# A change to a kernel

A Trainium2 kernel in raw Bass. Each change is traced through the code before it is run; then its result is given, and at the end why.

## The inputs

From the reference program:

~~~python
kernel_name = 'mk_gps_d2_gnn_r16_dc8b11'
~~~

The reference program's inputs, by name, type and shape:

~~~text
x: float32 [6250, 256]
src: int32 [106250]
dst: int32 [106250]
edge_attr_4: float32 [106250, 4]
edge_attr_8: float32 [106250, 8]
node_vec1: float32 [6250, 1]
L0_gnn_W: float32 [256, 256]
L0_gnn_att_src: float32 [4, 64]
L0_gnn_att_dst: float32 [4, 64]
L0_gnn_bias: float32 [256]
L0_mix_w_qkv: float32 [256, 768]
L0_mix_b_qkv: float32 [768]
L0_mix_kln_g: float32 [32]
L0_mix_kln_b: float32 [32]
L0_mix_vln_g: float32 [32]
L0_mix_vln_b: float32 [32]
L0_mix_w1: float32 [256, 256]
L0_mix_b1: float32 [256]
L0_mix_w2: float32 [256, 256]
L0_mix_b2: float32 [256]
L0_ffn_Wr: float32 [256, 8]
L0_ffn_br: float32 [8]
L0_ffn_W1: float32 [8, 256, 512]
L0_ffn_b1: float32 [8, 512]
L0_ffn_W2: float32 [8, 512, 256]
L0_ffn_b2: float32 [8, 256]
L0_ffn_gamma: float32 [256]
L0_ffn_beta: float32 [256]
L1_gnn_sc_w0: float32 [64, 64]
L1_gnn_sc_w1: float32 [64, 64]
L1_gnn_lin1_w0: float32 [64, 64]
L1_gnn_lin1_w1: float32 [64, 64]
L1_gnn_fc_w1: float32 [8, 64]
L1_gnn_fc_w2: float32 [64, 256]
L1_gnn_lin2_w00: float32 [64, 64]
L1_gnn_lin2_w01: float32 [64, 64]
L1_gnn_lin2_w10: float32 [64, 64]
L1_gnn_lin2_w11: float32 [64, 64]
L1_mix_Wqkv: float32 [1536, 256]
L1_mix_Wout: float32 [256, 512]
L1_mix_bout: float32 [256]
L1_ffn_attention_mask: float32 [8, 1, 1, 256]
L1_ffn_wr: float32 [256, 1]
L1_ffn_br: float32 [1]
L1_ffn_w1: float32 [256, 1024]
L1_ffn_b1: float32 [1024]
L1_ffn_w2: float32 [1024, 256]
L1_ffn_b2: float32 [256]
~~~

## The kernel

This version passes the check below. Parts that the changes do not touch are left out, as marked.

~~~python
from contextlib import ExitStack, contextmanager
import concourse.bass as bass
from concourse import mybir
F32 = mybir.dt.float32
I32 = mybir.dt.int32
BF16 = mybir.dt.bfloat16
U32 = mybir.dt.uint32
U16 = mybir.dt.uint16
ALU = mybir.AluOpType
ACT = mybir.ActivationFunctionType
AX = mybir.AxisListType
N = 6250
C = 256
R = 125
# ... lines 15 to 18 left out
P = 128
GT = 5
GE = P * GT
FULL = E // GE
GROUPS = FULL + 1
TAIL = (E - FULL * GE) // GT
ETILES = GROUPS * GT
SLOTS = 6
AHEAD = 3
W = 64
# ... lines 29 to 32 left out
H0, D0 = 4, 64
# ... lines 34 to 72 left out
def blocks(eng, body):
    for u in range(SLOTS):
        body(u, u, u, u, None)
    with eng.Fori(1, CHUNKS + 1) as k:
        for r in range(SLOTS):
            body(k * SLOTS + r, r, SLOTS, SLOTS * CHUNKS + SLOTS - 1, k)
    for u in range(SLOTS * (CHUNKS + 1), GROUPS):
        body(u, u % SLOTS, u, u, None)
# ... lines 81 to 115 left out
        last = nc.vector.tensor_scalar(xn[:, t, :], x[:, t, :], rn[:, t, 0:1], rn[:, t, 1:2], ALU.mult, ALU.add)
    return last
def front0(env, acc, den, iota, adst_all):
    nc, a, sem, ident, ones, stats = (env[k] for k in ("nc", "a", "sem", "ident", "ones", "stats"))
# ... lines 120 to 123 left out
    with ExitStack() as ctx:
        sb = lambda n, s, d=F32: ctx.enter_context(nc.sbuf_tensor("f0_" + n, s, d))
        pb = lambda n, s: ctx.enter_context(nc.psum_tensor("f0_" + n, s, F32))
# ... lines 127 to 142 left out
        grow, sp_ = sb("grow", [1, GROUPS]), sb("sp", [1, GROUPS])
# ... lines 144 to 146 left out
        pT, pH, pR = pb("pT", [128, 2, 512]), pb("pH", [128, 2, 512]), pb("pR", [P, 512])
# ... lines 148 to 155 left out
        with nc.Block() as block:
# ... lines 157 to 234 left out
            def _(v):
                def fold():
                    v.wait_ge(s_w, 48)
                    for i in range(2):
# ... lines 239 to 241 left out
                        for k in range(2):
                            nc.vector.tensor_reduce(wga[:, k, C + 4 * i:C + 4 * i + 4],
                                                    tmp[:, k, :].rearrange("p (h c) -> p h c", h=H0), AX.X, ALU.add)
# ... lines 245 to 247 left out
                def floats():
# ... lines 249 to 255 left out
                    for i, op in enumerate((ALU.min, ALU.max)):
                        nc.vector.tensor_reduce(gm[:, :, i], stf[:, :, :], AX.X, op)
                        nc.vector.tensor_reduce(gmt[:, i:i + 1], tailF[:, :], AX.X, op)
                    v.drain()
                    for i in range(2):
                        for b in range(NB):
                            last = nc.vector.tensor_scalar(gdiag[:, i, b, :], ident[0:QB, 0:QB], gm[:, b, i:i + 1], None, ALU.mult)
                    last.then_inc(s_mm, 1)
                def relative():
# ... lines 265 to 267 left out
                    nc.vector.tensor_copy(grow[:, :], pR[0:1, 0:GROUPS])
                    nc.vector.tensor_copy(baseI[:, 0:GROUPS], pR[0:1, 0:GROUPS])
                    v.drain()
                    nc.vector.tensor_tensor(out=sp_[:, :], in0=pR[0:1, GROUPS:2 * GROUPS], in1=grow[:, :], op=ALU.subtract)
                    v.drain()
                    nc.vector.tensor_reduce(spanI[:, :], sp_[:, :], AX.X, ALU.max)
                    nc.vector.tensor_tensor(out=dstRel[:, 0:ETILES].rearrange("p (g j) -> p g j", j=GT),
                                            in0=dstT[:, :].rearrange("p (g j) -> p g j", j=GT),
                                            in1=pR[:, 0:GROUPS].unsqueeze(2).broadcast_to([P, GROUPS, GT]), op=ALU.subtract)
# ... lines 277 to 356 left out
            def _(pe):
                def transposes(u, s, lo):
# ... lines 359 to 361 left out
                    for k in range(2):
                        for t in range(2):
                            last = nc.tensor.transpose(pT[:, s, k * CH + t * R:k * CH + t * R + R],
                                                       xn[:, s, t, 128 * k:128 * k + 128], ident[0:R, 0:R])
# ... lines 366 to 375 left out
                def ranges():
                    pe.wait_ge(s_mm, 1)
                    for i in range(2):
                        to = pR[:, GROUPS * i:GROUPS * i + GROUPS]
                        nc.tensor.matmul(to[:, 0:FULL], ones[0:QB, :], gdiag[:, i, :, :].rearrange("q b n -> q (b n)"),
                                         start=True, stop=True)
                        last = nc.tensor.matmul(to[:, FULL:GROUPS], ones[0:1, :], gmt[:, i:i + 1], start=True, stop=True)
# ... lines 383 to 411 left out
        out=out, in0=iota.unsqueeze(1).broadcast_to([P, GT, W]),
        in1=env["dstRel"][:, bass.ds(g * GT, GT)].unsqueeze(2).broadcast_to([P, GT, W]), op=ALU.is_equal)
def component_columns(t, k, h):
    n = 2 * k + h
    return t[:, 0:64] if n == 0 else t[:, 63 + n:252 + n + 1:3]
def edges0(env, acc, den, pI, adst_all):
    nc, a, sem, ident, ones = (env[k] for k in ("nc", "a", "sem", "ident", "ones"))
    srcI, baseI, g0, g0b = env["srcI"], env["baseI"], env["g0"], env["g0b"]
    pself = env["pself"]
    HD = 32
    LATE = SLOTS * (CHUNKS + 1)
    KEYS = [LATE + i for i in (2, 3, 6, 7, 8, 9)]
    with ExitStack() as ctx:
        sb = lambda n, s, d=F32: ctx.enter_context(nc.sbuf_tensor("e0_" + n, s, d))
        pb = lambda n, s: ctx.enter_context(nc.psum_tensor("e0_" + n, s, F32))
        ix = sb("ix", [P, SLOTS, GT], I32)
        rows = sb("rows", [P, SLOTS, GT, TAB0])
        dw = sb("dw", [W, SLOTS, 3 * H0], BF16)
        identB = sb("identB", [128, 128], BF16)
        oh = sb("oh", [P, SLOTS, GT, W], BF16)
        ohT = sb("ohT", [W, 2, GT, P], BF16)
        ee = sb("ee", [P, 6, GT, H0])
        lg = sb("lg", [P, GT, H0])
        p = sb("p", [P, 3, GT, H0])
        pp = sb("pp", [P, 3, GT, D0], BF16)
        left = sb("left", [P, GT, H0])
        ohp = sb("ohp", [P, 3, GT, H0, W])
        wkv = env["wkv0"][:, :].rearrange("p (k n) -> p k n", k=3)
        xk = sb("xk", [128, 2, CH])
        sq = sb("sq", [R, 2 * C])
        kvb = sb("kvb", [R, 2 * C])
        ss, sd, ri = (sb(n, [R, 2, 16]) for n in ("ss", "sd", "ri"))
# ... lines 444 to 450 stand in the diff
        eq = pI[:, W:W + GT * W].rearrange("p (j n) -> p j n", n=W)
        s_row = env["s_rows"][0:GT]
        s_dw = [sem(f"e0_dw{i}") for i in range(SLOTS)]
        s_ix, s_oh, s_T, s_ohT, s_E, s_lg, s_ed, s_p, s_ohp, s_acc, s_add = (
            sem("e0_" + n) for n in ("ix", "oh", "T", "ohT", "E", "logits", "exponents", "p", "weighted", "acc", "added"))
        s_xk, s_kv, s_sq, s_ss, s_sd, s_kvn, s_ks = (
            sem("kv_" + n) for n in ("x", "products", "squares", "sums", "deviations", "normalized", "added"))
        s_eq = sem("e0_equal")
        s_qw, s_wq, s_ld = sem("kv_weights"), sem("kv_prepared"), sem("ahead_inputs")
        s_bp, s_kvb, s_pb = sem("kv_bias_product"), sem("kv_bias_copied"), sem("kv_bias_placed")
        wqkv = sb("wqkv", [128, 3, 3 * C])
        cm = sb("cm", [128, 3, 8])
        amax, am1, amr, amb = sb("amax", [R, H0]), sb("am1", [H0, 1]), sb("amr", [1, H0]), sb("amb", [128, H0])
        dtab, g_ = sb("dtab", [R, TILES, H0]), sb("g_", [R, TILES, H0])
        w1 = sb("w1", [128, 2, C])
        b1c, bqc, gv = (sb(n, [128, 2]) for n in ("b1c", "bqc", "gv"))
        gk = sb("gk", [128, 2, HD])
        wk1 = env["wk1"][:, :].rearrange("p (b n) -> p b n", b=2)
        turned1 = sb("turned1", [128, 2, 512])
        centre = sb("centre", [128, 128])
        ksum, sv = sb("ksum", [128, 2]), sb("sv", [128, 2])
        wqT = env["wkv0"][:, 0:2 * C].rearrange("p (g n) -> p g n", g=2)
        wq = env["wkv0"][:, 2 * C:4 * C].rearrange("p (k n) -> p k n", k=2)
        m1 = wqkv[:, 0, 0:2 * C].rearrange("p (g n) -> p g n", g=2)
        kdiag, dcol = (wqkv[:, 1, C * i:C * i + C].rearrange("p (g n) -> p g n", g=2) for i in range(2))
        sA, kvT = (wqkv[:, 2, C * i:C * i + C].rearrange("p (g n) -> p g n", g=2) for i in range(2))
        s_fw = sem("fold_weights")
        s_f = {k: sem("fold_" + k) for k in ("wq", "qt", "qtc", "kd", "d", "dc", "kvT", "m", "mc", "g", "gc")}
        blank = sb("blank", [8 * T1, T1 // 2 * P])
        s_blank, s_zd, s_ew, s_kw, s_wo, s_t1, s_tc1 = (
            sem("ahead_" + n) for n in ("blank", "zeros", "weights", "key_weights", "out_weights", "turned", "copied"))
        s_td1 = [sem(f"ahead_stored{i}") for i in range(2)]
        s_am, s_amT, s_am1, s_amr, s_amrc, s_amb, s_gb = (
            sem("tab_" + n) for n in ("max", "T", "max1", "row", "row_copied", "broadcast", "self"))
        def one_pass():
            with nc.Block() as block:
                @block.gpsimd
                def _(pool):
                    def step(g, s, lo, hi, k):
                        at = ix[:, s, :] if k is not None else srcI[:, g * GT:g * GT + GT]
                        if k is not None:
                            pool.wait_ge(s_ix, g - SLOTS + 1)
                        if lo >= SLOTS:
                            hold(pool, s_acc, g - SLOTS + 1)
                        for j in range(GT):
# ... lines 496 to 498 left out
                            nc.gpsimd.indirect_dma_start(
                                out=rows[:, s, j, :], out_offset=None, in_=env["tab0"],
                                in_offset=bass.IndirectOffsetOnAxis(ap=at[:, j:j + 1], axis=0))\
# ... lines 502 to 504 left out
                def _(sp):
# ... lines 506 to 561 left out
                    def ahead(lo, hi):
                        if lo == SLOTS - 1:
# ... lines 564 to 573 left out
                        if lo == GROUPS - 1:
# ... lines 575 to 578 left out
                    def step(g, s, lo, hi, k):
# ... lines 580 to 582 left out
                        if lo >= SLOTS:
                            sp.wait_ge(s_E, g - SLOTS + 1)
                        sp.dma_start(dw[:, s, :], env["dst_tab"][bass.ds(base, W), :]).then_inc(s_dw[s], 16)
# ... lines 586 to 591 left out
                def _(act):
                    def turn(g, s, lo):
# ... lines 594 to 596 left out
                        nc.scalar.copy(ohT[:, s % 2, :, :],
# ... lines 598 to 608 left out
                    def step(g, s, lo, hi, k):
# ... lines 610 to 616 left out
                        if hi <= GROUPS - 3:
                            turn(g + 2, (s + 2) % SLOTS, lo + 2)
                        if k is not None and s in (0, 3):
                            act.wait_ge(s_kvb, 1)
                            hold(act, s_kvn, 2 * k + s // 3)
                            nc.scalar.copy(pKV[0:R, :], kvb[:, :]).then_inc(s_pb, 1)
                        if lo >= 3:
                            hold(act, s_acc, g - 2)
                        hold(act, s_ed, g + 1)
                        nc.scalar.activation(p[:, s % 3, :, :], ee[:, 4 + s % 2, :, :], ACT.Exp)
                        if hi < LATE:
                            nc.scalar.copy(ix[:, s, :], srcI[:, bass.ds((g + SLOTS) * GT, GT)]).then_inc(s_ix, 1)
                        nc.scalar.activation(pp[:, s % 3, :, 0:H0], ee[:, 4 + s % 2, :, :], ACT.Exp).then_inc(s_p, 1)
                        if k is not None and s in (1, 4):
                            hold(act, s_kv, 2 * k + 1 + s // 4)
                            nc.scalar.activation(sq[:, :], pKV[0:R, :], ACT.Square).then_inc(s_sq, 1)
                        if k is not None and s in (2, 5):
                            t = s // 5
                            hold(act, s_ss, 2 * k - 1 + t)
                            nc.scalar.activation(sd[:, t, :], ss[:, t, :], ACT.Sqrt, bias=epst[0:R, :], scale=1.0 / HD)\
                              .then_inc(s_sd, 1)
                        if lo == SLOTS - 1:
                            act.wait_ge(s_bp, 1)
                            nc.scalar.copy(kvb[:, :], pKV[0:R, :]).then_inc(s_kvb, 1)
                    blocks(act, step)
                @block.vector
                def _(v):
                    def bounds():
                        nc.vector.tensor_copy(identB[:, :], ident[:, :])
                        nc.vector.tensor_copy(env["den_parts"][:, :], ident[0:3 * H0, 0:H0])
                        v.drain()
                        for i in (1, 2):
                            nc.vector.tensor_tensor(out=env["den_parts"][:, :], in0=env["den_parts"][:, :],
                                                    in1=ident[0:3 * H0, H0 * i:H0 * i + H0], op=ALU.add)
                            v.drain()
                        nc.vector.tensor_reduce(amax[:, :], adst_all[:, :, 0:H0].rearrange("p t c -> p c t"), AX.X, ALU.max)\
# ... lines 653 to 664 stand in the diff
                                                op=ALU.add)
                        nc.vector.tensor_tensor(out=dtab[:, :, :], in0=adst_all[:, :, 4:8],
                                                in1=amb[0:R, :].unsqueeze(1).broadcast_to([R, TILES, H0]), op=ALU.add)
                        v.drain()
                        nc.vector.scalar_tensor_tensor(out=pself[:, :, :], in0=g_[:, :, :], scalar=0.2, in1=g_[:, :, :],
                                                       op0=ALU.mult, op1=ALU.max)
                        nc.vector.scalar_tensor_tensor(out=dtab[:, :, :], in0=dtab[:, :, :], scalar=0.2, in1=dtab[:, :, :],
                                                       op0=ALU.mult, op1=ALU.max)
                        v.drain()
                        nc.vector.tensor_tensor(out=g_[:, :, :], in0=pself[:, :, :], in1=dtab[:, :, :], op=ALU.subtract)
                        v.drain().then_inc(s_gb, 1)
                    def centered():
                        nc.vector.memset(pp[:, :, :, :], 0.0)
                        nc.vector.memset(epst[:, :], EPS)
                        nc.vector.memset(blank[:, :], 0.0).then_inc(s_blank, 1)
                        nc.vector.scalar_tensor_tensor(out=centre[:, :], in0=env["mask1"][:, :], scalar=-1.0 / 64,
                                                       in1=ident[:, :], op0=ALU.mult, op1=ALU.add)
                        v.wait_ge(s_qw, 32)
                        for s in (1, 2):
                            src = wqkv[:, :, :].rearrange("p k (h s d) -> p k h s d", s=3, d=HD)[:, :, :, s, :]
                            dst = wkv[:, :, (s - 1) * C:s * C].rearrange("p k (h d) -> p k h d", d=HD)
                            nc.vector.tensor_reduce(cm[:, :, :], src, AX.X, ALU.add)
                            v.drain()
                            nc.vector.tensor_scalar(cm[:, :, :], cm[:, :, :], -1.0 / HD, None, ALU.mult)
                            v.drain()
                            for k in range(3):
                                nc.vector.tensor_tensor(out=dst[:, k, :, :], in0=src[:, k, :, :],
                                                        in1=cm[:, k, :].unsqueeze(2).broadcast_to([128, 8, HD]), op=ALU.add)
                            v.drain()
                        v.drain().then_inc(s_wq, 1)
                    def hots(g, s, lo):
                        if lo >= SLOTS:
                            v.wait_ge(s_acc, g - SLOTS + 1)
                        one_hots(nc, env, iota, oh[:, s, :, :], g).then_inc(s_oh, 1)
                    def add(g, s):
                        base = v.value_load(baseI[0:1, bass.ds(g, 1)], min_val=0, max_val=N)
                        v.wait_ge(s_acc, g + 1)
                        for q in range(2):
                            w = acc[D0 * q:D0 * (q + 1), :, bass.ds(base, W)]
                            part = pU[D0 * q:D0 * (q + 1), s % 2, 0:4 * W].rearrange("p (k h n) -> p k h n", k=2, h=2)
                            nc.vector.tensor_tensor(out=w, in0=w, in1=part[:, :, q, :], op=ALU.add)
                        w = den[:, bass.ds(base, W)]
                        nc.vector.tensor_tensor(out=w, in0=w, in1=pU[0:3 * H0, s % 2, 4 * W:5 * W], op=ALU.add)\
                          .then_inc(s_add, 1)
                    def part(g, s, i):
                        if i == 0:
                            v.wait_ge(s_p, g + 1)
                            nc.vector.tensor_tensor(out=left[:, :, :], in0=p[:, s % 3, :, :], in1=pp[:, s % 3, :, 0:H0],
                                                    op=ALU.subtract)
                        elif i == 1:
                            nc.vector.tensor_copy(pp[:, s % 3, :, H0:2 * H0], left[:, :, :])
                        else:
                            nc.vector.tensor_tensor(out=pp[:, s % 3, :, 2 * H0:3 * H0], in0=left[:, :, :],
                                                    in1=pp[:, s % 3, :, H0:2 * H0], op=ALU.subtract)
                    def exponents(g, s, lo):
                        for j in range(GT):
                            v.wait_ge(s_row[j], 16 * (g + 1))
                        if lo >= 1:
# ... lines 723 to 729 stand in the diff
                        v.drain()
                        nc.vector.tensor_tensor(out=ee[:, 0, :, :], in0=rows[:, s, :, C:C + H0], in1=lg[:, :, :], op=ALU.add)
                        nc.vector.tensor_tensor(out=ee[:, 1, :, :], in0=lg[:, :, :],
                                                in1=amb[:, :].unsqueeze(1).broadcast_to([P, GT, H0]), op=ALU.add)
                        if lo >= 1:
                            part(g - 1, s - 1, 1)
                        v.drain()
                        nc.vector.scalar_tensor_tensor(out=ee[:, 2:4, :, :], in0=ee[:, 0:2, :, :], scalar=0.2,
                                                       in1=ee[:, 0:2, :, :], op0=ALU.mult, op1=ALU.max)
                        if lo >= 1:
                            part(g - 1, s - 1, 2)
                        v.drain()
                        nc.vector.tensor_tensor(out=ee[:, 0, :, :], in0=ee[:, 2, :, :], in1=ee[:, 3, :, :], op=ALU.subtract)
                        v.drain()
                        if lo >= 2:
                            v.wait_ge(s_p, g - 1)
                        nc.vector.tensor_scalar(ee[:, 4 + s % 2, :, :], ee[:, 0, :, :], 0.0, None, ALU.min)\
                          .then_inc(s_ed, 1)
                    def weighted(g, s, lo):
                        v.wait_ge(s_p, g + 1)
                        v.wait_ge(s_eq, g + 1)
                        nc.vector.tensor_tensor(
                            out=ohp[:, s % 3, :, :, :], in0=eq.unsqueeze(2).broadcast_to([P, GT, H0, W]),
                            in1=p[:, s % 3, :, :].unsqueeze(3).broadcast_to([P, GT, H0, W]), op=ALU.mult)\
                          .then_inc(s_ohp, 1)
                    def fold_queries():
                        v.wait_ge(s_kv, 2 + 2 * CHUNKS)
                        for k in range(2):
                            last = nc.vector.tensor_copy(
                                wq[:, k, :].rearrange("p (h d) -> p h d", d=HD),
                                wqkv[:, k, :].rearrange("p (h s d) -> p h s d", s=3, d=HD)[:, :, 0, :])
                        last.then_inc(s_f["wq"], 1)
                    def fold_rows():
# ... lines 763 to 767 left out
                        for g in range(2):
                            last = nc.vector.tensor_scalar(kdiag[:, g, :], ident[:, :], ksum[:, g:g + 1], None, ALU.mult)
# ... lines 770 to 803 left out
                    def step(g, s, lo, hi, k):
# ... lines 805 to 814 left out
                        if hi <= GROUPS - 3:
                            hots(g + 2, (s + 2) % SLOTS, lo + 2)
# ... lines 817 to 823 left out
                        if lo >= 1:
                            weighted(g - 1, (s - 1) % SLOTS, lo - 1)
                        if k is not None and s in (1, 4):
                            v.wait_ge(s_sq, 2 * k - 1 + s // 4)
                            nc.vector.tensor_reduce(ss[:, s // 4, :], sq[:, :].rearrange("p (g d) -> p g d", d=HD), AX.X,
# ... lines 829 to 846 left out
                        if lo == LATE + 5:
                            fold_out()
                        if lo == hi and lo in KEYS:
                            n = KEYS.index(lo)
                            v.wait_ge(s_t1, n + 1)
                            if n >= 2:
                                v.wait_ge(s_td1[n % 2], 16 * (n // 2))
                            nc.vector.tensor_copy(turned1[:, n % 2, :], pKV[:, :]).then_inc(s_tc1, 1)
                            if n < 2:
                                fold_affine(n)
                        if lo == GROUPS - 1:
                            v.wait_ge(s_ohp, g)
                            one_hots(nc, env, iota, eq, g).then_inc(s_eq, 1)
                            for i in range(3):
                                part(g, s, i)
                                v.drain()
                            weighted(g, s, lo)
                            for i in (2, 1, 0):
                                v.drain()
                                add(g - i, s + i)
                            v.drain()
                    blocks(v, step)
                @block.tensor
                def _(pe):
                    def turn(g, s, lo):
                        if lo >= 1:
                            pe.wait_ge(s_ohT, g)
                        hold(pe, s_oh, g + 1)
                        for j in range(GT):
                            last = nc.tensor.transpose(pT[0:W, P * j:P * (j + 1)], oh[:, s, j, :], identB[:, :])
                        last.then_inc(s_T, 1)
# ... lines 878 to 887 stand in the diff
                        pe.wait_ge(s_ohp, g + 1)
                        if lo >= 2:
                            pe.wait_ge(s_add, g - 1)
                        for j in range(GT):
                            for k in range(2):
                                nc.tensor.matmul(pU[:, s % 2, 2 * W * k:2 * W * (k + 1)], rows[:, s, j, 128 * k:128 * k + 128],
                                                 ohp[:, s % 3, j, 2 * k:2 * k + 2, :], start=j + k == 0, stop=j == GT - 1,
                                                 skip_group_check=True)
                        for j in range(GT):
                            last = nc.tensor.matmul(pU[0:D0, s % 2, 4 * W:5 * W], pp[:, s % 3, j, :], oh[:, s, j, :],
                                                    start=False, stop=j == GT - 1, skip_group_check=True)
                        last.then_inc(s_acc, 1)
                    def products(t):
                        for i in range(2):
                            last = nc.tensor.matmul(pKV[0:R, :], xk[:, i, t * R:t * R + R], wkv[:, i, :], start=False,
                                                    stop=i == 1, skip_group_check=True)
                        last.then_inc(s_kv, 1)
                    def key_weights(n):
                        if n == 0:
                            pe.wait_ge(s_kw, 32)
                            pe.wait_ge(s_f["dc"], 1)
                        elif n == 2:
                            pe.wait_ge(s_f["gc"], 1)
                        else:
                            pe.wait_ge(s_tc1, n)
                        if n == 4:
                            pe.wait_ge(s_wo, 16)
                        for i in range(4):
                            to = pKV[:, 128 * i:128 * i + 128]
                            if n < 4:
                                for h in range(2):
# ... lines 919 to 921 left out
                            else:
                                f = 512 * (i % 2) + 128 * (2 * (n - 4) + i // 2)
                                last = nc.tensor.transpose(to, wk1[:, 0, f:f + 128], ident[:, :])
                        last.then_inc(s_t1, 1)
                    def gram(k, t, n):
# ... lines 927 to 930 left out
                        for q in range(2):
                            last = nc.tensor.matmul(pS[:, 258 + q:259 + q], kvn[:, t, q, 0:128], ones[0:R, 0:1],
                                                    start=False, stop=False, skip_group_check=True)
                        last.then_inc(s_ks, 1)
                    def fold(n):
                        pg = pKV[:, :].rearrange("p (g n) -> p g n", g=2)
                        if n == 0:
                            pe.wait_ge(s_f["wq"], 1)
                            for g in range(2):
                                for k in range(2):
                                    last = nc.tensor.transpose(pg[:, g, 128 * k:128 * k + 128],
                                                               wq[:, k, 128 * g:128 * g + 128], ident[:, :])
                            last.then_inc(s_f["qt"], 1)
                        if n == 1:
                            pe.wait_ge(s_f["qtc"], 1)
                            pe.wait_ge(s_f["kd"], 1)
                            for g in range(2):
                                last = nc.tensor.matmul(pKV[:, 128 * g:128 * g + 128], ones[:, :], kdiag[:, g, :], start=True,
                                                        stop=True)
                            last.then_inc(s_f["d"], 1)
                        if n == 4:
                            pe.wait_ge(s_f["kvT"], 2)
                            pe.wait_ge(s_tc1, 2)
                            pe.wait_ge(s_fw, 16 * 20)
                            for g in range(2):
                                last = nc.tensor.matmul(pg[:, g, :], kvT[:, g, :], w1[:, g, :], start=True, stop=True)
                            last.then_inc(s_f["m"], 1)
                        if n == 5:
                            pe.wait_ge(s_f["mc"], 1)
                            for k in range(2):
                                for g in range(2):
                                    nc.tensor.matmul(pg[:, k, :], wqT[:, g, 128 * k:128 * k + 128], m1[:, g, :],
                                                     start=g == 0, stop=g == 1)
                            for f in range(2):
                                for g in range(2):
                                    last = nc.tensor.matmul(pS[:, 300 + f:301 + f], m1[:, g, 128 * f:128 * f + 128], bqc[:, g:g + 1],
                                                            start=g == 0, stop=g == 1)
                            last.then_inc(s_f["g"], 1)
                    def step(g, s, lo, hi, k):
                        if lo == 0:
                            nc.tensor.matmul(pS[:, 0:260], env["zeros"][0:1, :],
                                             env["zeros"][0:1, 0:65].unsqueeze(1).broadcast_to([1, 4, 65]), start=True,
                                             stop=False, skip_group_check=True).then_inc(s_kv, 1)
                            nc.tensor.matmul(pKV[:, :], env["zeros"][0:1, :],
# ... lines 975 to 996 stand in the diff
                              .then_inc(s_bp, 1)
                        if k is not None and s == 0:
                            gram(k, 1, 0)
                            pe.wait_ge(s_xk, 16 * k)
                            pe.wait_ge(s_pb, 2 * k - 1)
                            products(0)
                        if k is not None and s == 3:
                            gram(k, 0, 1)
                            pe.wait_ge(s_pb, 2 * k)
                            products(1)
                        if lo == LATE:
                            gram(CHUNKS + 1, 1, 0)
                        if LATE <= lo <= LATE + 5:
                            fold(lo - LATE)
                        if lo == hi and lo in KEYS:
                            key_weights(KEYS.index(lo))
                        if lo == GROUPS - 1:
                            sums(g - 1, (s - 1) % SLOTS, lo - 1)
                            sums(g, s, lo)
                    blocks(pe, step)
        window_loop(env, iota, one_pass, s_row, GROUPS,
                    s_dw + [s_ix, s_oh, s_eq, s_T, s_ohT, s_E, s_lg, s_ed, s_p, s_ohp, s_acc, s_add,
                            s_xk, s_kv, s_sq, s_ss, s_sd, s_kvn, s_ks, s_qw, s_wq, s_bp, s_kvb, s_pb,
                            s_am, s_amT, s_am1, s_amr, s_amrc, s_amb, s_gb,
                            s_blank, s_zd, s_ew, s_kw, s_wo, s_t1, s_tc1, s_ld, s_fw] + s_td1 + list(s_f.values()),
                    W, GROUPS)
def row_bc(ap, parts):
    return ap.rearrange("(o n) -> o n", o=1).broadcast_to([parts, ap.shape[0]])
def first_inputs(env):
    a, b = env["wk1"], env["wkv0"]
    return [tuple(t[0:n, i:i + 2 * w].rearrange("p (t c) -> p t c", t=2) for t, n, i, w in (
        (a, R, C * 2 * s, C), ((a, b)[s], R, 4 * C * (1 - s), TAB0), ((a, b)[s], 128, (4 * C) * (1 - s) + 2 * TAB0, CH)))
        for s in range(2)]
def back0(env, acc, den):
    nc, a, sem, ident, ones, stats = (env[k] for k in ("nc", "a", "sem", "ident", "ones", "stats"))
# ... lines 1032 to 1034 left out
    with ExitStack() as ctx:
        sb = lambda n, s, d=F32: ctx.enter_context(nc.sbuf_tensor("b0_" + n, s, d))
        pb = lambda n, s: ctx.enter_context(nc.psum_tensor("b0_" + n, s, F32))
# ... lines 1038 to 1056 left out
        pU, pH, pO, pT = (pb("pU", [R, 2, 512]), pb("pH", [128, 2, 512]), pb("pO", [R, 2, 512]), pb("pT", [128, 512]))
# ... lines 1058 to 1070 left out
        with nc.Block() as block:
# ... lines 1072 to 1098 left out
            def _(act):
# ... lines 1100 to 1141 left out
                def step(u, r, lo, hi):
                    s, n = r % 2, (r + 1) % 4
                    if lo == 0:
                        for i in range(2):
                            pick(i, i, i)
                        nc.scalar.activation(warm[:, :], ones[0:1, 0:1], ACT.Gelu)
# ... lines 1148 to 1173 left out
            def _(v):
# ... lines 1175 to 1188 left out
                def step(u, q, lo, hi):
                    s = q % 2
                    if lo == 0:
# ... lines 1192 to 1195 left out
                        nc.vector.tensor_copy(ones3[:, :], ones[0:3, 0:R])
# ... lines 1197 to 1206 left out
                        nc.vector.tensor_scalar(crow[:, 3, :], cpart[:, 0, :], ident[0:3, 0:1], None, ALU.mult)
                        v.drain()
                        nc.vector.scalar_tensor_tensor(out=crow[:, 0, :], in0=cpart[:, 1, :], scalar=ident[0:3, 1:2],
                                                       in1=crow[:, 3, :], op0=ALU.mult, op1=ALU.add)
                        v.drain()
                        for t in range(2):
                            nc.vector.scalar_tensor_tensor(out=crow3[:, t, :], in0=cpart[:, 2, :], scalar=ident[0:3, 2:3],
# ... lines 1214 to 1260 left out
            def _(pe):
                def front(u, q, s, lo):
# ... lines 1263 to 1265 left out
                    for t in range(2):
                        for k in range(2):
                            nc.tensor.transpose(pU[:, s, t * C + 128 * k:t * C + 128 * k + 128],
                                                us[:, s, k, t * R:t * R + R], ident[:, :])
# ... lines 1270 to 1283 left out
                def turn(u, s, lo):
# ... lines 1285 to 1287 left out
                    for k in range(2):
                        for t in range(2):
                            last = nc.tensor.transpose(pT[:, k * CH + t * R:k * CH + t * R + R],
                                                       xn1[:, s, t, 128 * k:128 * k + 128], ident[0:R, 0:R])
# ... lines 1292 to 1315 left out
def ffn0(env, z):
    nc, a, sem, ident, ones, stats = (env[k] for k in ("nc", "a", "sem", "ident", "ones", "stats"))
# ... lines 1318 to 1320 left out
    with ExitStack() as ctx:
        sb = lambda n, s, d=F32: ctx.enter_context(nc.sbuf_tensor("m_" + n, s, d))
        pb = lambda n, s: ctx.enter_context(nc.psum_tensor("m_" + n, s, F32))
# ... lines 1324 to 1328 left out
        lg = sb("lg", [1, 8, E8])
# ... lines 1330 to 1344 left out
        pH, pO, pT = pb("pH", [128, NF // 2, 512]), pb("pO", [R, 512]), pb("pT", [128, 512])
        st = z[0:QB1, 2, 0:NB * GE1].bitcast(I32).rearrange("q (b e) -> q b e", b=NB)
        gm = sb("gm", [QB1, 2, NB, SUB])
        at = [0]
        def part(parts, n):
            at[0] += n
            return z[0:parts, 3, at[0] - n:at[0]]
# ... lines 1352 to 1361 left out
        pY = pb("pY", [R, 512])
# ... lines 1363 to 1368 left out
        s_b1, s_w2, s_ws, s_l, s_act, s_l2, s_e, s_wb = (
            sem("m_" + n) for n in ("biases1", "weights2", "scaled", "logits", "exp", "l2", "experts", "wB"))
# ... lines 1371 to 1375 left out
        with nc.Block() as block:
# ... lines 1377 to 1473 left out
            def _(act):
                for n, (i, w) in enumerate(((1, E8), (3, E8), (6, 2))):
                    act.wait_ge(s_l2, n + 1)
                    nc.scalar.activation(lg[:, i, 0:w], lg[:, i, 0:w], ACT.Exp).then_inc(s_act, 1)
                nc.scalar.activation(lg[:, 7, 0:1], ones[0:1, 0:1], ACT.Gelu)
# ... lines 1479 to 1536 left out
            def _(v):
                ts, tt = nc.vector.tensor_scalar, nc.vector.tensor_tensor
                v.wait_ge(s_l, 1)
                nc.vector.scalar_tensor_tensor(out=lg[:, 0, :], in0=pO[0:1, 0:E8], scalar=1.0 / N, in1=br[:, :],
                                               op0=ALU.mult, op1=ALU.add)
                v.drain()
                def softmax(src, dst, n, w, m):
                    nc.vector.tensor_reduce(sm[:, m:m + 1], lg[:, src, 0:w], AX.X, ALU.max)
                    v.drain()
                    ts(lg[:, dst, 0:w], lg[:, src, 0:w], sm[:, m:m + 1], None, ALU.subtract).then_inc(s_l2, 1)
                    v.wait_ge(s_act, n + 1)
                    nc.vector.tensor_reduce(sm[:, m + 1:m + 2], lg[:, dst, 0:w], AX.X, ALU.add)
# ... lines 1549 to 1552 left out
                ts(lg[:, 1, :], lg[:, 1, :], sm[:, 1:2], None, ALU.mult)
                v.drain()
                ts(lg[:, 2, :], lg[:, 1, :], float(N) / CAPACITY, None, ALU.mult)
                v.drain()
                nc.vector.reciprocal(lg[:, 2, :], lg[:, 2, :])
                v.drain()
                ts(lg[:, 2, :], lg[:, 2, :], 1.0, None, ALU.min)
                v.drain()
                tt(out=lg[:, 4, :], in0=lg[:, 1, :], in1=lg[:, 2, :], op=ALU.mult)
                v.drain()
                softmax(4, 3, 1, E8, 2)
                ts(lg[:, 3, :], lg[:, 3, :], sm[:, 3:4], None, ALU.mult)
                v.drain()
                nc.vector.max(lg[:, 5, :], lg[:, 3, :])
                v.drain()
                nc.vector.max_index(ei[:, :], lg[:, 5, :], lg[:, 3, :])
                v.drain().then_inc(s_e, 1)
                softmax(5, 6, 2, 2, 4)
                ts(sm[:, 6:8], lg[:, 6, 0:2], sm[:, 5:6], None, ALU.mult)
                v.drain().then_inc(s_wb, 1)
                def extremes():
# ... lines 1574 to 1577 left out
                    for i, op in enumerate((ALU.min, ALU.max)):
                        for b in range(NB):
                            nc.vector.tensor_reduce(gm[:, i, b, :], stf[:, b, :].rearrange("q (s e) -> q s e", s=SUB), AX.X, op)
                    v.drain().then_inc(s_mm, 1)
                def relative():
# ... lines 1583 to 1589 left out
                    nc.vector.tensor_reduce(env["spanI"][:, :], sp_[:, :], AX.X, ALU.max)
# ... lines 1591 to 1674 left out
            def _(pe):
# ... lines 1676 to 1679 left out
                nc.tensor.matmul(pT[:, 0:2], ones[0:1, :], sm[0:1, 6:8], start=True, stop=True).then_inc(s_l, 1)
# ... lines 1681 to 1704 left out
                def turn(u, s, lo):
# ... lines 1706 to 1708 left out
                    for k in range(2):
                        for t in range(2):
                            last = nc.tensor.transpose(pT[:, k * CH + t * R:k * CH + t * R + R],
                                                       xn2[:, s, t, 128 * k:128 * k + 128], ident[0:R, 0:R])
# ... lines 1713 to 1741 left out
def edges1(env, z):
    nc, a, sem, ident = (env[k] for k in ("nc", "a", "sem", "ident"))
# ... lines 1744 to 1747 left out
    with ExitStack() as ctx:
        sb = lambda n, s, d=F32: ctx.enter_context(nc.sbuf_tensor("e1_" + n, s, d))
        pb = lambda n, s: ctx.enter_context(nc.psum_tensor("e1_" + n, s, F32))
# ... lines 1751 to 1766 left out
        pH = pb("pH", [128, 512])
        pT = pH[0:8 * T1, P * PAIRS:P * (PAIRS + 1)]
        pW, pU, pKV, pS = pb("pW", [P, 4, 512]), pb("pU", [128, 512]), pb("pKV", [128, 512]), pb("pS", [128, 512])
# ... lines 1770 to 1791 left out
        def one_pass():
            with nc.Block() as block:
                @block.gpsimd
                def _(pool):
                    def step(g, r, lo, hi, c):
                        at = ix[:, r, :] if lo < hi else srcI[:, g * T1:g * T1 + T1]
# ... lines 1798 to 1801 left out
                        for j in range(T1):
# ... lines 1803 to 1807 left out
                            nc.gpsimd.indirect_dma_start(
                                out=rows[:, r % PER, j, :], out_offset=None, in_=env["tab1"],
                                in_offset=bass.IndirectOffsetOnAxis(ap=at[:, j:j + 1], axis=0))\
# ... lines 1811 to 1843 left out
                def _(act):
# ... lines 1845 to 1882 left out
                    def step(g, r, lo, hi, c):
                        q = r % PER
                        if lo == 0:
                            nc.scalar.activation(ta[0:1, 0:1], env["ones"][0:1, 0:1], ACT.Silu)
# ... lines 1887 to 1998 left out
                def _(pe):
                    def front(g, s, lo, c):
# ... lines 2001 to 2003 left out
                        nc.tensor.transpose(pT, edges[:, s, 0:8 * T1], ident[:, :])\
# ... lines 2005 to 2040 left out
                    def flip(g):
                        pe.wait_ge(s_us, g + 1)
                        for k in range(4):
                            last = nc.tensor.transpose(pU[:, QW * k:QW * k + QW], us[:, 128 * k:128 * k + 128],
                                                       ident[0:QW, 0:QW])
# ... lines 2046 to 2127 left out
def back1(env, z):
    nc, a, sem, ident, stats, attr = (env[k] for k in ("nc", "a", "sem", "ident", "stats", "attr"))
# ... lines 2130 to 2132 left out
    with ExitStack() as ctx:
        sb = lambda n, s, d=F32: ctx.enter_context(nc.sbuf_tensor("b1_" + n, s, d))
        pb = lambda n, s: ctx.enter_context(nc.psum_tensor("b1_" + n, s, F32))
# ... lines 2136 to 2146 left out
        pA, pB = pb("pA", [R, 2, 512]), pb("pB", [R, 2, 512])
# ... lines 2148 to 2156 left out
        with nc.Block() as block:
# ... lines 2158 to 2230 left out
            def _(v):
                def weigh(u, s):
# ... lines 2233 to 2236 left out
                    nc.vector.tensor_reduce(wsel[:, bass.ds(u * 2, 2)], pr[:, :, :], AX.X, ALU.add)
# ... lines 2238 to 2292 left out
def ffn1(env):
    nc, a, sem, ident, ones, wsel = (env[k] for k in ("nc", "a", "sem", "ident", "ones", "wsel"))
# ... lines 2295 to 2303 left out
    with ExitStack() as ctx:
        sb = lambda n, s, d=F32: ctx.enter_context(nc.sbuf_tensor("o_" + n, s, d))
        pb = lambda n, s: ctx.enter_context(nc.psum_tensor("o_" + n, s, F32))
# ... lines 2307 to 2310 left out
        onesB, before, beforeB = sb("onesB", [R, R], BF16), sb("before", [R, 2, R]), sb("beforeB", [R, 2, R], BF16)
# ... lines 2312 to 2324 left out
        both = sb("both", [R, 2, TILES], BF16)
# ... lines 2326 to 2347 left out
        pH, pO, pS = pb("pH", [128, NF // 2, 512]), pb("pO", [R, 2, 512]), pb("pS", [128, 512])
        pT = pb("pT", [128, 512])
# ... lines 2350 to 2355 left out
        def select(v):
# ... lines 2357 to 2378 left out
            for n in range(ROUNDS):
# ... lines 2380 to 2384 left out
                with nc.allow_low_precision(reason="counts up to 50"):
                    nc.vector.tensor_reduce(cnt[:, :], cmp_[:, :, :], AX.X, ALU.add)
# ... lines 2387 to 2463 left out
        with nc.Block() as block:
# ... lines 2465 to 2530 left out
            def _(act):
                nc.scalar.copy(onesB[:, :], ones[0:R, 0:R]).then_inc(s_cast, 1)
# ... lines 2533 to 2535 left out
                nc.scalar.activation(warm[:, :], ones[0:1, 0:1], ACT.Gelu_apprx_tanh)
# ... lines 2537 to 2563 left out
            def _(pe):
# ... lines 2565 to 2592 left out
                def turn(u):
# ... lines 2594 to 2596 left out
                    for k in range(2):
                        for t in range(tiles(u)):
                            last = nc.tensor.transpose(pT[:, k * CH + t * R:k * CH + t * R + R],
                                                       xg[:, u % 4, t, 128 * k:128 * k + 128], ident[0:R, 0:R])
# ... lines 2601 to 2631 left out
            def _(v):
                select(v)
                v.wait_ge(s_w, 64)
                for u in range(UNITS):
# ... lines 2636 to 2640 left out
                    nc.vector.tensor_reduce(dot[:, 0:n], pr[:, 0:n, :], AX.X, ALU.add)
# ... lines 2642 to 2673 left out
def gps_kernel(nc, a, out):
# ... lines 2675 to 2678 left out
    with nc.allow_non_contiguous_dma(reason="bias columns and rows of a strided weight"), ExitStack() as ctx:
        sb = lambda n, s, d=F32: ctx.enter_context(nc.sbuf_tensor(n, s, d))
        env = dict(
# ... lines 2682 to 2691 left out
            ident=sb("ident", [128, 128]), ones=sb("ones", [128, 128]), zeros=sb("zeros", [1, 128]),
# ... lines 2693 to 2705 left out
        ident, ones, zeros = env["ident"], env["ones"], env["zeros"]
        with phase(env):
            s_zero = env["sem"]("const_zeroed")
            with nc.Block() as block:
                @block.gpsimd
                def _(pool):
                    nc.gpsimd.memset(ident[:, :], 0.0).then_inc(s_zero, 1)
                    nc.gpsimd.memset(ones[:, :], 1.0)
                    nc.gpsimd.memset(zeros[:, :], 0.0)
                    pool.wait_ge(s_zero, 1)
                    nc.gpsimd.affine_select(out=ident[:, :], in_=ident[:, :], compare_op=ALU.not_equal, fill=1.0,
# ... lines 2717 to 2753 left out
    last = index[E - GE1:E]
# ... lines 2755 to 2783 left out
~~~

## The check

Each version is built for the chip and then run in the instruction-level simulator with its race detector on. The run must end, and the outputs must be finite and agree with the reference within bounds. A version can fail by a data race, a semaphore race, a deadlock, NaN or inf, wrong values, a read of memory that it has not written, or a refusal by the build. The simulator fills memory that was never written with NaN and refuses most reads of bytes that still belong to an earlier tile. The race detector takes semaphore waits and drains, with what follows from them, as order. Queue order serves between TensorE's matmuls and transposes, except in the row-tile case below; on another engine it does not order a compute instruction's write after an earlier compute instruction's read, whatever the distance. It also counts as data races, when nothing orders them, two engines on one PSUM bank and 32-partition quadrant, reads included; two matmuls from different row tiles of one tiling mode into one bank and quadrant; and two Pool instructions in which different Q7 cores both read or both write the same 16 partitions, the cores being counted from each operand's start partition. A wait on an engine's compute instruction covers its earlier compute instructions. Most reads of SBUF or PSUM bytes last written under another tensor's name are refused, padding included.

## Change 1, to the kernel above

~~~diff
--- before.py
+++ after.py
@@ -444,7 +444,7 @@
         kvn = sb("kvn", [R, 2, 4, 129])
         epst = sb("epst", [128, 1])
         pT = ctx.enter_context(nc.psum_tensor("e0_pT", [128, 1024], BF16))
-        pE = pb("pE", [P, 512])
+        pE = pb("pE", [P, 2, 512])
         pU = pb("pU", [128, 2, 512])
         pKV, pS = pb("pKV", [128, 512]), pb("pS", [128, 512])
         iota = pI[:, 0:W]
@@ -653,12 +653,12 @@
                           .then_inc(s_am, 1)
                         hots(0, 0, 0)
                         v.wait_ge(s_amT, 1)
-                        nc.vector.tensor_reduce(am1[:, :], pE[0:H0, 0:R], AX.X, ALU.max).then_inc(s_am1, 1)
+                        nc.vector.tensor_reduce(am1[:, :], pE[0:H0, 0, 0:R], AX.X, ALU.max).then_inc(s_am1, 1)
                         hots(1, 1, 1)
                         v.wait_ge(s_amr, 1)
-                        nc.vector.tensor_copy(amr[:, :], pE[0:1, 128:128 + H0]).then_inc(s_amrc, 1)
+                        nc.vector.tensor_copy(amr[:, :], pE[0:1, 0, 128:128 + H0]).then_inc(s_amrc, 1)
                         v.wait_ge(s_amb, 1)
-                        nc.vector.tensor_copy(amb[:, :], pE[:, 256:256 + H0]).then_inc(s_amrc, 1)
+                        nc.vector.tensor_copy(amb[:, :], pE[:, 0, 256:256 + H0]).then_inc(s_amrc, 1)
                         v.drain()
                     def selves():
                         nc.vector.tensor_tensor(out=g_[:, :, :], in0=adst_all[:, :, 0:4], in1=adst_all[:, :, 4:8],
@@ -723,7 +723,7 @@
                             v.wait_ge(s_ed, g)
                         v.wait_ge(s_E, g + 1)
                         nc.vector.tensor_reduce(
-                            lg[:, :, :], pE[:, 0:3 * H0 * GT].rearrange("p (j i c) -> p j c i", i=3, c=H0), AX.X,
+                            lg[:, :, :], pE[:, s % 2, 0:3 * H0 * GT].rearrange("p (j i c) -> p j c i", i=3, c=H0), AX.X,
                             ALU.add).then_inc(s_lg, 1)
                         if lo >= 1:
                             part(g - 1, s - 1, 0)
@@ -878,10 +878,10 @@
                     def logits(g, s, lo):
                         pe.wait_ge(s_ohT, g + 1)
                         pe.wait_ge(s_dw[s], (g // SLOTS + 1) * 16)
-                        if lo >= 1:
-                            pe.wait_ge(s_lg, g)
+                        if lo >= 2:
+                            pe.wait_ge(s_lg, g - 1)
                         for j in range(GT):
-                            last = nc.tensor.matmul(pE[:, 3 * H0 * j:3 * H0 * j + 3 * H0], ohT[:, s % 2, j, :], dw[:, s, :],
+                            last = nc.tensor.matmul(pE[:, s % 2, 3 * H0 * j:3 * H0 * j + 3 * H0], ohT[:, s % 2, j, :], dw[:, s, :],
                                                     start=True, stop=True)
                         last.then_inc(s_E, 1)
                     def sums(g, s, lo):
@@ -975,22 +975,22 @@
                                              env["zeros"][0:1, :].unsqueeze(1).broadcast_to([1, 4, 128]), start=True,
                                              stop=True).then_inc(s_kv, 1)
                             pe.wait_ge(s_am, 1)
-                            nc.tensor.transpose(pE[0:H0, 0:R], amax[:, :], ident[0:R, 0:R]).then_inc(s_amT, 1)
+                            nc.tensor.transpose(pE[0:H0, 0, 0:R], amax[:, :], ident[0:R, 0:R]).then_inc(s_amT, 1)
                             turn(0, 0, 0)
                             pe.wait_ge(s_am1, 1)
-                            nc.tensor.transpose(pE[0:1, 128:128 + H0], am1[:, :], ident[0:H0, 0:H0]).then_inc(s_amr, 1)
+                            nc.tensor.transpose(pE[0:1, 0, 128:128 + H0], am1[:, :], ident[0:H0, 0:H0]).then_inc(s_amr, 1)
                             pe.wait_ge(s_amrc, 1)
-                            nc.tensor.matmul(pE[:, 256:256 + H0], ones[0:1, :], amr[:, :], start=True, stop=True)\
+                            nc.tensor.matmul(pE[:, 0, 256:256 + H0], ones[0:1, :], amr[:, :], start=True, stop=True)\
                               .then_inc(s_amb, 1)
                             turn(1, 1, 1)
                             pe.wait_ge(s_amrc, 2)
                             logits(0, 0, 0)
+                        if hi <= GROUPS - 2:
+                            logits(g + 1, (s + 1) % SLOTS, lo + 1)
                         if hi <= GROUPS - 3:
                             turn(g + 2, (s + 2) % SLOTS, lo + 2)
                         if lo >= 2:
                             sums(g - 2, (s - 2) % SLOTS, lo - 2)
-                        if hi <= GROUPS - 2:
-                            logits(g + 1, (s + 1) % SLOTS, lo + 1)
                         if lo == SLOTS - 1:
                             pe.wait_ge(s_wq, 1)
                             nc.tensor.matmul(pKV[0:R, :], ones[0:1, 0:R], wkv[0:1, 2, :], start=True, stop=True)\
~~~

### Trace

1. Hunks in order.
   - Allocation: `pE` grows from `[P, 512]` to `[P, 2, 512]` fp32, from one 2 KiB bank to two.
   - `bounds`: three Vector reads gain index 0.
   - `exponents`: the logits reduction reads `pE[:, s % 2, ...]`.
   - `logits`: the wait becomes `s_lg >= g - 1` from `lo >= 2` on, and the output goes to bank `s % 2`.
   - PE `step`: the three prologue outputs gain index 0, and `logits(g + 1, ...)` moves ahead of `turn(g + 2, ...)` and `sums(g - 2, ...)`.

2. PSUM space. `pT` is 1024 bf16 = 2048 B, one bank; `pE` is 2, `pU` 2, `pKV` 1, `pS` 1: seven banks. `pI` comes from outside and needs columns up to W + GT*W = 64 + 320 = 384, at most one bank if it is PSUM. The total is then 8, and the Trainium skill's PSUM page gives 8 banks per partition. The allocation of `pI` and any other outer PSUM tensor is left out. `acc` spans over 6250 columns by 2 in fp32, about 50 KB per partition, so it cannot be PSUM. The fit is exact on printed lines.

3. Shapes. `pE[:, s % 2, 0:60]` is `[128, 60]`, rearranged to j=5, i=3, c=4 as before. The matmul output `12*j : 12*j+12` stays within one bank. `pE[0:4, 0, 0:125]`, `pE[0:1, 0, 128:132]` and `pE[:, 0, 256:260]` match the old shapes. Each Vector instruction has one PSUM tensor input, which is legal. Every logits matmul has `start=True, stop=True` and does not accumulate, so clearing the bank's bits harms nothing already written.

4. Slot parity. The slot is `g % 6`; six is even, so `s % 2 == g % 2` in prologue, loop (`k * SLOTS + r`) and tail. The call `logits(g + 1, (s + 1) % SLOTS, lo + 1)` at s = 5 gives slot 0 with g + 1 a multiple of 6: parity holds. Reader and writer of one group name the same bank.

5. Is bank reuse ordered? Group g overwrites what group g-2 left. The reader of g-2 is the `tensor_reduce` in `exponents(g-2)`, whose `.then_inc(s_lg, 1)` brings `s_lg` to g-1. `logits(g)` waits exactly for `g - 1`. Trips:
   - g = 0: no wait; bank 0 was last read by the `amb` copy, and `pe.wait_ge(s_amrc, 2)` stands before `logits(0, 0, 0)`.
   - g = 1: no wait; bank 1 has no earlier reader in the pass.
   - g = 2: waits `s_lg >= 1`, the read of group 0.
   - g = 12, called in the loop with lo = 7: waits 11, the read of group 10.
   - g = GROUPS-1: waits GROUPS-2, the read of GROUPS-3.

   Meanwhile Vector may read g-1 in the other bank, which the collision rule allows.

6. Is the read after the write ordered? `exponents(g)` keeps `v.wait_ge(s_E, g + 1)`. PE may now be one group ahead, with `s_E` at g+2; the wait is still met only after `logits(g)` has incremented. All `s_E` increments come from PE in order, and PE matmuls complete in program order, so no foreign increment can meet the wait.

7. Does the move deadlock at the start? PE step 0 runs `logits(0)`, then `logits(1)`, which waits `s_ohT >= 2` and `s_dw[1] >= 16`. The old next call, `turn(2)`, itself waited `s_ohT >= 2`, so that need is not new. It is produced from `turn(1, 1, 1)`, already issued. The `dw` load of group 1 has no `s_E` wait because `lo >= SLOTS` is false. SP's other early lines are left out; none printed needs `turn(2)`.

8. Middle trip, PE step 20: `logits(21)` needs four things.
   - `s_ohT >= 22`: ACT's copy for group 21 follows `turn(21)` from PE step 19. ACT turns two groups ahead, so this is its step 19, and its step 18 holds only `s_ed` 19 and `s_acc` 16.
   - `s_lg >= 20`: `exponents(19)` needs `s_E >= 20`, which is `logits(19)` from PE step 18.
   - `s_dw[3]`: SP waits `s_E >= 16`.
   - Vector before that: `hots(21)` needs `s_acc >= 16`, or `sums(15)` from PE step 17.

   Nothing needs `turn(22)` or `sums(18)`, which now come later in step 20. No cycle appears.

9. `s_E` now covers less. Formerly `s_E >= g+1` (PE step g-1) also covered `sums(g-3)` and `turn(g+1)`; now only `sums(g-4)` and `turn(g)`. Who might have leaned on that?
   - `ohp`: `weighted(g-1)` overwrites the slot `sums(g-4)` read. It waits `s_p >= g`, and ACT reaches that after `hold(act, s_acc, g - 3)` in its step g-1, which is `sums(g-4)`. Closed without `s_E`.
   - Final `weighted(G)`, G = GROUPS-1: it waits `s_p >= G+1`, behind ACT's `s_acc >= G-2`, which is `sums(G-3)`. Closed.
   - `oh`: `hots` waits `s_acc >= g-5` for its group, covering `sums(g-6)`.
   - `pp` and `p`: ACT holds `s_acc >= g-2` before writing either.
   - `dw`: slot g waits `s_E >= g-5`, the read by `logits(g-6)`.

10. `ohT`: ACT overwrites slot g%2 for group g+2 after `logits(g)`. ACT's wait lines are left out, but its copy depends on `turn(g+2)`, and PE issues that after both `logits(g)` and `logits(g+1)`. The move strengthens this side. `pT`: `turn(g+2)` keeps `s_ohT >= g+2`, so ACT has finished copying group g+1.

11. The looser `s_lg` wait also gave PE knowledge of Vector progress. Later PE writes carry their own waits: `sums` has `s_ohp >= g+1` and `s_add >= g-1` for two `pU` banks; `products` has `s_pb`; the printed fold stages and `key_weights` have `s_f` or `s_tc1`. The `gram` waits are left out and unchanged.

12. Row tiles: logits matmuls use K = 64, their new neighbours `turn` and `sums` use K = 128 into `pT` and `pU`. Those are other banks, so no pair of row tiles meets. Tail: `logits` stops at `hi <= GROUPS - 2`, so the last call is group GROUPS-1, and the final two `sums` follow unchanged.

13. Weighing. The riskiest new access is the PE write of group g into bank g%2 while Vector may lag; `pe.wait_ge(s_lg, g - 1)` closes it against the read of g-2. The reduced cover of `s_E` is replaced by `s_p` and `s_acc` waits. The residual doubt is the exact eight-bank fit with unseen outer tensors, plus left-out SP and ACT waits. The forecast is that the version passes.

Verdict before the run: it passes the check (chance of passing: 90 in 100).

### Result

The version passed the check. It also gave the right result on a Trainium2 chip.

## Why change 1 passed

A near version failed with a data race:

~~~text
PsumBankConflict: PSUM bank conflict (core 0): DVE READ(e0_pE) and the earlier PE WRITE(e0_pE) both use PSUM bank 2, partitions 0-31, and nothing orders them: the earlier instruction is PE instruction #229 and engine DVE is only synchronized with PE instructions through #224.
Prior Instruction I-4691 :  PE Matmult out=[dt.float32@e0_pE_set+112:[[512, 128], [1, 12]]] in=[dt.bfloat16@e0_dw_set+12:[[72, 64], [1, 12]], dt.bfloat16@e0_ohT_set+1152:[[1280, 64], [1, 128]]] start_tensor_calc=True stop_tensor_calc=True tile_size=(64, 128) tile_position=(0, 0)  update:S[e0_E]++1
[cut]
~~~

From that version to this one (the hunks that bear on the fault; 2 others are left out):

~~~diff
--- before.py
+++ after.py
@@ -445,5 +445,5 @@
         epst = sb("epst", [128, 1])
         pT = ctx.enter_context(nc.psum_tensor("e0_pT", [128, 1024], BF16))
-        pE = pb("pE", [P, 512])
+        pE = pb("pE", [P, 2, 512])
         pU = pb("pU", [128, 2, 512])
         pKV, pS = pb("pKV", [128, 512]), pb("pS", [128, 512])
@@ -724,5 +724,5 @@
                         v.wait_ge(s_E, g + 1)
                         nc.vector.tensor_reduce(
-                            lg[:, :, :], pE[:, 64 * (s % 2):64 * (s % 2) + 3 * H0 * GT].rearrange("p (j i c) -> p j c i", i=3, c=H0), AX.X,
+                            lg[:, :, :], pE[:, s % 2, 0:3 * H0 * GT].rearrange("p (j i c) -> p j c i", i=3, c=H0), AX.X,
                             ALU.add).then_inc(s_lg, 1)
                         if lo >= 1:
@@ -881,7 +881,6 @@
                         if lo >= 2:
                             pe.wait_ge(s_lg, g - 1)
-                        at = 64 * (s % 2)
                         for j in range(GT):
-                            last = nc.tensor.matmul(pE[:, at + 3 * H0 * j:at + 3 * H0 * j + 3 * H0], ohT[:, s % 2, j, :], dw[:, s, :],
+                            last = nc.tensor.matmul(pE[:, s % 2, 3 * H0 * j:3 * H0 * j + 3 * H0], ohT[:, s % 2, j, :], dw[:, s, :],
                                                     start=True, stop=True)
                         last.then_inc(s_E, 1)
~~~

The easiest place to break is Vector's reduction of group g while PE, now one group ahead, writes group g+1. `v.wait_ge(s_E, g + 1)` covers only `logits(g)`, and PE's `s_lg >= g - 1` orders only the read two groups back. Nothing orders the neighbours, so they must sit in different banks. `pE[:, s % 2, ...]` in both places, over the `[P, 2, 512]` allocation, provides that.

The near version had the same waits but kept both halves in one bank at `64 * (s % 2)`. In the message, `e0_pE_set+112` is 64 + 12·4, `e0_dw_set+12` is slot 1, and `e0_ohT_set+1152` is 640 + 4·128: the last matmul of `logits(1)`, #229. DVE was synchronized through #224, five matmuls earlier, likely the end of `logits(0)`. The DVE read is likely `exponents(0)`; the printed part of the message does not show it.

The columns are disjoint (0–59 against 64–123), but the checker counts by bank and 32-partition quadrant. The Trainium skill's PSUM page states the same rule for the chip: different addresses in one bank and quadrant still collide.

The trace in hindsight. The forecast was right. Step 5 decided it: the two-group wait, with "Vector may read g-1 in the other bank".

Step 8 is false where it says ACT's step 18 "holds only `s_ed` 19 and `s_acc` 16". Since 18 = 6·3, `s in (0, 3)` applies, so it also has `act.wait_ge(s_kvb, 1)` and holds `s_kvn` for 6.

Step 12 leaves out that the K=1 `amb` matmul and the K=64 `logits(0)` both write `pE` bank 0; the stationary operands of both start at partition 0, so they are not on different row tiles and "no pair of row tiles meets" holds. `s_amrc` 2 separates them.

Steps 2, 7, 10 and 11 leaned on left-out lines: outer PSUM tensors, SP's and ACT's waits, `gram`. The run settles the bank fit and shows no deadlock or reported race there.

To carry over. When a PSUM buffer is doubled so that TensorE can run a group ahead of its Vector reader, check that the two halves lie in different banks as well as that the reuse wait names the read two groups back. Disjoint columns of one bank do not suffice.
